# A change to a kernel

A Trainium2 kernel in raw Bass. Each change is traced through the code before it is run; then its result is given, and at the end why.

## The inputs

The reference program's inputs, by name, type and shape:

~~~text
x: float32 [12500, 64]
src: int32 [200000]
dst: int32 [200000]
edge_attr_32: float32 [200000, 32]
edge_type_8: int32 [200000]
edge_weight1: float32 [200000, 1]
L0_gnn_W1n: float32 [64, 128]
L0_gnn_b1n: float32 [128]
L0_gnn_W2n: float32 [128, 64]
L0_gnn_b2n: float32 [64]
L0_gnn_W1e: float32 [32, 64]
L0_gnn_b1e: float32 [64]
L0_gnn_W2e: float32 [64, 64]
L0_gnn_b2e: float32 [64]
L0_gnn_res_w: float32 [1]
L0_gnn_dp_scale: float32 [1]
L0_gnn_gamma: float32 [64]
L0_gnn_beta: float32 [64]
L1_gnn_weight: float32 [4, 64, 64]
L1_gnn_w_comp: float32 [8, 4]
L1_gnn_h_bias: float32 [64]
~~~

## The kernel

This version passes the check below. Parts that the changes do not touch are left out, as marked.

~~~python
import concourse.bass as bass
from concourse import mybir
from contextlib import ExitStack
def kernel_body(
    nc: bass.Bass,
    x: bass.AP,
    src: bass.AP,
    dst: bass.AP,
    edge_attr: bass.AP,
    edge_type: bass.AP,
    edge_weight: bass.AP,
    W1n: bass.AP,
# ... lines 13 to 27 left out
):
    f32 = mybir.dt.float32
    bf16 = mybir.dt.bfloat16
    i32 = mybir.dt.int32
    ALU = mybir.AluOpType
    ACT = mybir.ActivationFunctionType
    AX = mybir.AxisListType
    P = 128
    N, F = x.shape
    E, DE = edge_attr.shape
    R, B = w_comp.shape
    H = W1n.shape[1]
    SLOPE, EPS = 0.1, 1e-5
    assert F == 64 and H == P and DE * 4 == P and B == 4 and 2 * F == P
    NB = -(-N // P)
    LAST_ROWS = N - (NB - 1) * P
    PAIRS = NB // 2
    assert NB == 2 * PAIRS and PAIRS % 2 == 1
    J = 4
    ST = P * J
    FULL = E // ST
    TAIL_P = (E - FULL * ST) // J
    assert TAIL_P * J == E - FULL * ST and 0 < TAIL_P < P
    GROUP = 5
    BODY = 2 * GROUP
    BODIES = FULL // BODY
    assert FULL == BODY * BODIES
    TILES = FULL + 1
    AHEAD = 3
    RC = FULL // P
    R_REST = FULL - RC * P
    node_table = nc.dram_tensor("node_table", (NB * P, F), f32, kind="Internal").ap()
    node_table2 = nc.dram_tensor("node_table2", (NB * P, F), f32, kind="Internal").ap()
    def grouped(a):
        return a[0 : FULL * ST].rearrange("(g s p j) -> g p s j", s=GROUP, p=P, j=J)
    def rest(a):
        return a[FULL * ST : E].rearrange("(p j) -> p j", j=J)
    weight_flat = edge_weight.rearrange("e o -> (e o)")
    attr_groups = edge_attr[0 : FULL * ST, :].rearrange("(g s p j) k -> g p s (j k)", s=GROUP, p=P, j=J)
    attr_rest = edge_attr[FULL * ST : E, :].rearrange("(p j) k -> p (j k)", j=J)
    ctx = ExitStack()
    with ctx:
        def sb(name, shape, dt=f32):
            return ctx.enter_context(nc.sbuf_tensor(name, shape, dt))
        def pb(name, shape, dt=f32):
            return ctx.enter_context(nc.psum_tensor(name, shape, dt))
# ... lines 74 to 81 stand in the diff
        work_i = work[:, :].bitcast(i32)
        at_w = 2 * J * B * F
        is_rel = work[:, at_w : at_w + GROUP * J * R].rearrange("p (e r) -> p e r", r=R)
        at_w += GROUP * J * R
        coef_terms = work[:, at_w : at_w + GROUP * J * B * R].rearrange("p (e b r) -> p e b r", b=B, r=R)
        at_w += GROUP * J * B * R
        onehot_x = work[:, at_w : at_w + J * P].rearrange("p (j n) -> p j n", j=J)
        at_w += J * P
        onehot = work[:, at_w : at_w + 2 * J * P].rearrange("p (r j n) -> p r j n", r=2, j=J)
        dst_rows = work_i[:, 0 : RC * ST].rearrange("p (c e) -> p c e", c=RC)
        dst_rows_r = work_i[0:R_REST, RC * ST : (RC + 1) * ST]
        dst_rows_t = work_i[0:1, (RC + 1) * ST : (RC + 1) * ST + TAIL_P * J]
        at_w = (RC + 2) * ST
        b2e_parts = work[0:1, at_w : at_w + 3 * J * F // 2].bitcast(bf16).rearrange(
            "o (t j f) -> o t j f", t=3, j=J)
        rows = sb("rows", [P, BODY, J, F])
# ... lines 98 to 115 stand in the diff
        b1n_c = sb("b1n_c", [H, 1])
        b1n_low = sb("b1n_low", [H, 1])
        b2n_r = sb("b2n_r", [P, F])
        W1e_d = sb("W1e_d", [P, 2, P])
        W2e_d = sb("W2e_d", [P, P])
        b1e_c = sb("b1e_c", [P, 1])
        b1e_low = sb("b1e_low", [P, 1])
# ... lines 123 to 125 left out
        b2e_3 = sb("b2e_3", [3, J * F], bf16)
        ones_3 = sb("ones_3", [3, P], bf16)
# ... lines 128 to 133 left out
        basis = sb("basis", [P, 2, F])
        wcomp_r = sb("wcomp_r", [P, R, B])
        RCH = RC + 2
# ... lines 137 to 156 stand in the diff
        s_pool = sem("s_pool")
        s_zero = sem("s_zero")
        s_b2e = sem("s_b2e")
        s_b2e3 = sem("s_b2e3")
        s_setup = sem("s_setup")
        s_spans = sem("s_spans")
        s_bcast = sem("s_bcast")
        s_control = sem("s_control")
        s_dve = sem("s_dve")
# ... lines 166 to 181 left out
        gathered = [[sem(f"gathered{l}_{u}") for u in range(BODY)] for l in range(2)]
        transposed = sem("transposed")
        attr_copied = sem("attr_copied")
        mm1_done = sem("mm1_done")
        low_ready = sem("low_ready")
        hid_ready = sem("hid_ready")
# ... lines 188 to 199 stand in the diff
        x_scattered = [sem(f"x_scattered{l}") for l in range(2)]
        x_added = [sem(f"x_added{l}") for l in range(2)]
        centered = sem("centered")
        squared = sem("squared")
        var_ready = sem("var_ready")
        std_ready = sem("std_ready")
# ... lines 206 to 210 left out
        def tile_of(i, u):
            return i * BODY + u
        def slot_of(u):
            return u % BODY
        def half_of(u):
            return (u % BODY) // GROUP
        def uses(i, u):
            return i + (u // BODY) + 1
        def const_loads(sp):
# ... lines 220 to 224 left out
            ld(W1n_d[0:F, 0, :], W1n)
            ld(W1n_d[F:P, 1, :], W1n)
            ld(W2n_s[:], W2n)
            ld(b1n_c[:], b1n.rearrange("(p o) -> p o", o=1))
            ld(b2n_r[:], b2n.rearrange("(o f) -> o f", o=1).to_broadcast([P, F]))
            for pr in range(2):
                for h in range(2):
                    at = (2 * pr + h) * DE
                    ld(W1e_d[at : at + DE, pr, h * F : h * F + F], W1e)
            ld(W2e_d[0:F, 0:F], W2e)
            ld(W2e_d[F:P, F:P], W2e)
            b1e_v = b1e.rearrange("(p o) -> p o", o=1)
            ld(b1e_c[0:F, :], b1e_v)
            ld(b1e_c[F:P, :], b1e_v)
            ld(b2e_f[:], b2e.rearrange("(o f) -> o f", o=1))
            ld(gamma_r[:], gamma.rearrange("(o f) -> o f", o=1).to_broadcast([P, F]))
            ld(beta_r[:], beta.rearrange("(o f) -> o f", o=1).to_broadcast([P, F]))
            ld(hbias_r[:], h_bias.rearrange("(o f) -> o f", o=1).to_broadcast([P, F]))
            ld(res_c[:], res_w.rearrange("(o f) -> o f", o=1).to_broadcast([P, 1]))
            ld(dp_c[:], dp_scale.rearrange("(o f) -> o f", o=1).to_broadcast([P, 1]))
            ld(basis[:], rel_basis.rearrange("(q b) i o -> (b i) q o", q=2))
# ... lines 246 to 251 left out
        NODE_STORES = PAIRS // 2 + 1
        MID_STORES = CHUNKS
        ALL_GATHERS = 16 * J
        @block.sync
        def _(sp):
# ... lines 257 to 262 left out
            sp.dma_start(x_sb[:, cut : NB - 1, :], x_main[:, cut:, :]).then_inc(s_rows, 16)
            sp.dma_start(x_sb[0:LAST_ROWS, NB - 1, :], x[(NB - 1) * P : N, :]).then_inc(s_rows, 16)
# ... lines 265 to 274 left out
            sp.dma_start(b2e_3[:], b2e_parts.rearrange("o t j f -> o t (j f)")).then_inc(s_b2e3, 16)
            def load_group(l, h, g):
# ... lines 277 to 282 left out
                if l == 0:
                    sp.dma_start(attr[:, h, :, :], attr_groups[g]).then_inc(attr_loaded[h], 16)
# ... lines 285 to 291 left out
            def load_tail(l):
                sp.dma_start(src_ix[0:TAIL_P, 0, 0:J], rest(src)).then_inc(src_loaded[l][0], 16)
                sp.dma_start(dst_ix[0:TAIL_P, 0, 0:J], rest(dst)).then_inc(dst_loaded[l][0], 16)
                if l == 0:
                    sp.dma_start(attr[0:TAIL_P, 0, 0, :], attr_rest).then_inc(attr_loaded[0], 16)
                else:
                    sp.dma_start(etype[0:TAIL_P, 0, 0:J], rest(edge_type)).then_inc(type_loaded[0], 16)
                    sp.dma_start(enorm[0:TAIL_P, 0, 0:J], rest(weight_flat)).then_inc(norm_loaded[0], 16)
            def layer_loads(l):
                with sp.Fori(0, BODIES - 1) as i:
                    for h in range(2):
                        sp.wait_ge(msg_ready[l], i * BODY + (h + 1) * GROUP)
                        load_group(l, h, i * 2 + (2 + h))
                sp.wait_ge(msg_ready[l], (BODIES - 1) * BODY + GROUP)
# ... lines 306 to 308 left out
            table_v = node_table[0 : (NB - 2) * P, :].rearrange("(i b p) f -> i p b f", b=4, p=P)
            with sp.Fori(0, PAIRS // 2) as i:
                sp.wait_ge(node_out, i * 2 + 2)
                sp.dma_start(table_v[i], xt_all[:, bass.ds(i * 4, 4), :]).then_inc(table_ready, 16)
            sp.wait_ge(node_out, PAIRS)
            sp.dma_start(
                node_table[(NB - 2) * P :, :].rearrange("(b p) f -> p b f", p=P), xt_all[:, NB - 2 :, :]
            ).then_inc(table_ready, 16)
            layer_loads(0)
            sp.wait_ge(msg_ready[0], TILES)
# ... lines 319 to 327 left out
            for c in range(CHUNKS2):
                sp.wait_ge(normed2, c + 1)
                lo, hi = c * CH2, min((c + 1) * CH2, NB - 1)
# ... lines 331 to 333 left out
            sp.dma_start(out[(NB - 1) * P : N, :], x_sb[0:LAST_ROWS, NB - 1, :]).then_inc(s_out, 16)
            sp.wait_ge(s_out, 16 * (CHUNKS2 + 1))
        @block.gpsimd
        def _(pool):
            nc.gpsimd.memset(W1n_d[:], 0.0).then_inc(s_zero, 1)
            nc.gpsimd.memset(W1e_d[:], 0.0).then_inc(s_zero, 1)
# ... lines 340 to 347 stand in the diff
            ).then_inc(s_pool, 1)
            nc.gpsimd.memset(ones_3[:], 1.0).then_inc(s_pool, 1)
            def stage(q, k):
                pool.wait_ge(s_rows, 16 * 5)
                nc.gpsimd.tensor_copy(
                    x_pair[:, k, :], x_sb[:, bass.ds(q * 2, 2), :].rearrange("p b f -> p (b f)")
# ... lines 354 to 363 left out
            nc.gpsimd.memset(acc0[:], 0.0).then_inc(s_pool, 1)
            nc.gpsimd.memset(acc1[:], 0.0).then_inc(s_pool, 1)
            def gather(l, i, u, slot_used=None):
                table = (node_table, node_table2)[l]
                if slot_used is not None:
                    pool.wait_ge(msg_ready[l], slot_used)
                if (u % GROUP) == 0:
                    pool.wait_ge(src_loaded[l][half_of(u)], uses(i, u) * 16)
                pool.sem_inc(gathers_begun, 1)
                for j in range(J):
                    col = (u % GROUP) * J + j
                    nc.gpsimd.indirect_dma_start(
                        rows[:, slot_of(u), j, :], None, table,
                        bass.IndirectOffsetOnAxis(ap=src_ix[:, half_of(u), col : col + 1], axis=0),
                    ).then_inc(gathered[l][slot_of(u)], 16)
            for l in range(2):
                ready, count = ((table_ready, 16 * NODE_STORES), (table2_ready, 16 * MID_STORES))[l]
                pool.wait_ge(ready, count)
                for u in range(BODY):
                    gather(l, 0, u)
                with pool.Fori(1, BODIES) as i:
                    for u in range(BODY):
                        gather(l, i, u, i * BODY + (u + 1 - BODY))
                gather(l, BODIES, 0, FULL + 1 - BODY)
        @block.scalar
        def _(act):
            act.wait_ge(s_const, 16 * CONST_LOADS)
            nc.scalar.mul(b1n_low[:], b1n_c[:], SLOPE).then_inc(s_setup, 1)
            nc.scalar.mul(b1e_low[:], b1e_c[:], SLOPE).then_inc(s_setup, 1)
            act.wait_ge(s_setup, 2)
            def node_copy(q):
                act.wait_ge(node_T, q + 1)
                nc.scalar.copy(attrT[:], ps_T[:]).then_inc(node_copied, 1)
# ... lines 397 to 403 stand in the diff
                for k in range(2):
                    node_copy(i * 2 + (k + 1))
                    node_lower(i * 2 + k, k)
            node_lower(PAIRS - 1, 0)
            def edge_copy(i, u):
                act.wait_ge(transposed, tile_of(i, u) + 1)
                nc.scalar.copy(attrT[:], ps_T[:]).then_inc(attr_copied, 1)
# ... lines 411 to 426 stand in the diff
            for u in range(BODY + 1):
                step(BODIES - 1, u)
            def square(k, count, cols):
                act.wait_ge(centered, count)
                nc.scalar.activation(work[:, cols], acc0[:, :, :].rearrange("p b f -> p (b f)")[:, cols],
# ... lines 432 to 438 stand in the diff
            for c in range(CHUNKS):
                for norm in range(2):
                    n += 1
                    cols, blocks = chunk(c, CH)
                    square(0, n, cols)
                    root(n, blocks)
            for c in range(CHUNKS2):
                n += 1
                cols, blocks = chunk(c, CH2)
                square(0, n, cols)
                root(n, blocks)
        @block.vector
        def _(dve):
            steps = [0]
            def link(ins):
# ... lines 454 to 461 stand in the diff
            link(nc.vector.tensor_tensor(scale_c[:], res_c[:], dp_c[:], ALU.mult))
            rest_of = b2e_f
            for t in range(3):
                part = b2e_parts[:, t, :, :]
                link(nc.vector.tensor_copy(part, rest_of[:].rearrange("o (j f) -> o j f", j=1).to_broadcast([1, J, F])))
                if t < 2:
                    link(nc.vector.tensor_copy(b2e_up[:], b2e_parts[:, t, 0, :]))
                    link(nc.vector.tensor_tensor(b2e_res[:], rest_of[:], b2e_up[:], ALU.subtract))
                    rest_of = b2e_res
            dve.sem_inc(s_b2e, 1)
            dve.wait_ge(s_rows, 16 * 5)
            for v, op in enumerate((ALU.min, ALU.max)):
# ... lines 474 to 493 stand in the diff
                nc.vector.tensor_tensor(
                    xt_all[:, bass.ds(q * 2, 2), :],
                    ps_o[k][:, 0 : 2 * F].rearrange("p (b f) -> p b f", b=2),
                    b2n_r[:].rearrange("p (o f) -> p o f", o=1).to_broadcast([P, 2, F]),
                    ALU.add,
                ).then_inc(node_out, 1)
            dve.wait_ge(s_b2e3, 16)
            node_hidden(0, 0)
            with dve.Fori(0, PAIRS // 2) as i:
                for k in range(2):
# ... lines 504 to 512 stand in the diff
                s = tile_of(i, u)
                nc.vector.tensor_tensor(
                    rel[:, h, :, :],
                    dst_ix[:, h, :].rearrange("p (s j) -> p s j", j=J),
# ... lines 517 to 610 stand in the diff
                return slice(c * n * F, (c + 1) * n * F), slice(c * n, (c + 1) * n)
            def by_block(ap, n):
                return ap.rearrange("p (b f) -> p b f", f=F)
            def over_features(ap, n):
                return ap.rearrange("p (b o) -> p b o", o=1).to_broadcast([P, n, F])
            def over_blocks(ap, n):
                return ap.rearrange("p (o f) -> p o f", o=1).to_broadcast([P, n, F])
            def center(c, n):
                cols, bl = blocks_of(c, n)
                o = by_block(o_all[:, cols], n)
                link(nc.vector.tensor_reduce(mean[:, bl], o, axis=AX.X, op=ALU.add))
                link(nc.vector.tensor_scalar(mean[:, bl], mean[:, bl], 1.0 / F, None, ALU.mult))
                nc.vector.tensor_tensor(o, o, over_features(mean[:, bl], n), ALU.subtract).then_inc(centered, 1)
            def variance(c, n, count):
                cols, bl = blocks_of(c, n)
                dve.wait_ge(squared, count)
                link(nc.vector.tensor_reduce(var[:, bl], by_block(work[:, cols], n), axis=AX.X, op=ALU.add))
                nc.vector.tensor_scalar(var[:, bl], var[:, bl], 1.0 / F, EPS, ALU.mult, ALU.add).then_inc(
                    var_ready, 1
                )
# ... lines 631 to 644 stand in the diff
                n_norm += 1
                variance(c, CH, n_norm)
                link(by_std(o, c, CH, n_norm, o))
                link(nc.vector.tensor_tensor(o, o, over_blocks(gamma_r[:], CH), ALU.mult))
                link(nc.vector.tensor_tensor(o, o, over_blocks(beta_r[:], CH), ALU.add))
                link(nc.vector.tensor_tensor(o_all[:, cols], o_all[:, cols], x_all[:, cols], ALU.add))
# ... lines 651 to 653 left out
                by_std(o, c, CH, n_norm, by_block(x_all[:, cols], CH)).then_inc(normed, 1)
            def coefficients(i, u, rows_p=P, cols=GROUP * J):
                h = half_of(u)
                dve.wait_ge(type_loaded[h], uses(i, u) * 16)
                link_l(nc.vector.tensor_tensor(
                    is_rel,
                    etype[:, h, :].rearrange("p (e o) -> p e o", o=1).to_broadcast([P, GROUP * J, R]),
                    iota_f[:].rearrange("p (o r) -> p o r", o=1).to_broadcast([P, GROUP * J, R]),
                    ALU.is_equal))
                dve.wait_ge(norm_loaded[h], uses(i, u) * 16)
                link_l(nc.vector.tensor_tensor(
                    is_rel, is_rel,
                    enorm[:, h, :].rearrange("p (e o) -> p e o", o=1).to_broadcast([P, GROUP * J, R]),
                    ALU.mult))
                link_l(nc.vector.tensor_tensor(
                    coef_terms,
# ... lines 670 to 677 stand in the diff
                ins.then_inc(s_link, 1)
# ... lines 679 to 685 stand in the diff
                    scaled[:, ring, :, :, :],
                    rows[:, slot_of(u), :, :].rearrange("p j (o f) -> p j o f", o=1).to_broadcast([P, J, B, F]),
                    coef[:, h, at : at + J, :].rearrange("p j (b o) -> p j b o", o=1).to_broadcast([P, J, B, F]),
                    ALU.mult,
                ).then_inc(msg_ready[1], 1)
            def prepare1(i, u, tail=False):
                if tail:
                    relative_tail(1)
                    coefficients(i, u)
# ... lines 695 to 717 stand in the diff
                o = by_block(o_all[:, cols], CH2)
                dve.wait_ge(transformed, c + 1)
                nc.vector.tensor_tensor(
                    o, by_block(ps_o[c % 2][:, 0 : CH2 * F], CH2), over_blocks(hbias_r[:], CH2), ALU.add
                ).then_inc(bias_added, 1)
                dve.wait_ge(bias_added, c + 1)
                link(nc.vector.scalar_tensor_tensor(
                    o_all[:, cols], o_all[:, cols], 0.0, x_all[:, cols], ALU.max, ALU.add))
                center(c, CH2)
                n_norm += 1
                variance(c, CH2, n_norm)
# ... lines 729 to 735 stand in the diff
                    rows_c = (P, R_REST, 1)[max(0, c - RC + 1)]
                    at = FULL if c == RCH - 1 else c * P
                    last = nc.tensor.matmul(
                        ps_agg[v][:, at : at + rows_c],
                        spans[0:rows_c, c, v : v + 1].to_broadcast([rows_c, P]),
                        ident[0:rows_c, 0:rows_c], start=True, stop=True,
                    )
            last.then_inc(s_bcast, 1)
            def node_transpose(q, k):
                pe.wait_ge(node_staged, q + 1)
                nc.tensor.transpose(ps_T[:], x_pair[:, k, :], ident[:]).then_inc(node_T, 1)
            def node_first(q, k):
# ... lines 748 to 754 stand in the diff
                pe.wait_ge(node_hid, q + 1)
                for b in range(2):
                    last = nc.tensor.matmul(
                        ps_o[k][:, b * F : (b + 1) * F], hid[:, k, b * P : (b + 1) * P], W2n_s[:],
                        start=True, stop=True,
                    )
                last.then_inc(node_mm2, 1)
# ... lines 762 to 777 left out
            further, k_reg, x_done = (pe.alloc_register(f"pe_{n}") for n in ("further", "k", "x_done"))
            def attr_transpose(i, u):
                if u % GROUP == 0:
                    pe.wait_ge(attr_loaded[half_of(u)], uses(i, u) * 16)
                nc.tensor.transpose(ps_T[:], attr[:, half_of(u), u % GROUP, :], ident[:]).then_inc(
                    transposed, 1
                )
            def edge_first(i, u):
# ... lines 786 to 802 stand in the diff
            def sum_by_target(l, hot, bank, ring):
# ... lines 804 to 810 stand in the diff
                    for j in range(J):
                        last = nc.tensor.matmul(
                            bank[:, pr * P : (pr + 1) * P],
                            scaled[:, ring, j, 2 * pr : 2 * pr + 2, :].rearrange("p b f -> p (b f)"),
# ... lines 815 to 841 stand in the diff
            pe.wait_ge(node_out, PAIRS)
# ... lines 843 to 861 stand in the diff
                    pe.wait_ge(bias_added, c - 1)
# ... lines 863 to 869 stand in the diff
_INS = ['x', 'src', 'dst', 'edge_attr_32', 'edge_type_8', 'edge_weight1', 'L0_gnn_W1n', 'L0_gnn_b1n', 'L0_gnn_W2n',
        'L0_gnn_b2n', 'L0_gnn_W1e', 'L0_gnn_b1e', 'L0_gnn_W2e', 'L0_gnn_b2e', 'L0_gnn_res_w', 'L0_gnn_dp_scale',
        'L0_gnn_gamma', 'L0_gnn_beta', 'L1_gnn_weight', 'L1_gnn_w_comp', 'L1_gnn_h_bias']
_OUTS = [((12500, 64), 'float32')]
def kernel(**inputs):
# ... lines 875 to 884 left out
    for i, (shape, dtype) in enumerate(_OUTS):
# ... lines 886 to 891 left out
~~~

## The check

Each version is built for the chip and then run in the instruction-level simulator with its race detector on. The run must end, and the outputs must be finite and agree with the reference within bounds. A version can fail by a data race, a semaphore race, a deadlock, NaN or inf, wrong values, a read of memory that it has not written, or a refusal by the build. The simulator fills memory that was never written with NaN and refuses most reads of bytes that still belong to an earlier tile.

## Change 1, to the kernel above

~~~diff
--- before.py
+++ after.py
@@ -74,8 +74,8 @@
         def sem(name):
             return ctx.enter_context(nc.semaphore(name))
         x_sb = sb("x_sb", [P, NB, F])
-        acc0 = sb("acc0", [P, NB, F])
-        acc1 = sb("acc1", [P, NB, 2, P])
+        acc0 = sb("acc0", [P, NB + 1, F])
+        acc1 = sb("acc1", [P, 2, (NB + 1) * P])
         work = sb("work", [P, NB * F])
         xt_all = work[:, :].rearrange("p (b f) -> p b f", f=F)
         scaled = work[:, 0 : 2 * J * B * F].rearrange("p (r j b f) -> p r j b f", r=2, j=J, b=B)
@@ -98,18 +98,20 @@
         attr = sb("attr", [P, 2, GROUP, J * DE])
         src_ix = sb("src_ix", [P, 2, GROUP * J], i32)
         dst_ix = sb("dst_ix", [P, 2, GROUP * J], i32)
-        etype = sb("etype", [P, 2, GROUP * J], i32)
-        enorm = sb("enorm", [P, 2, GROUP * J])
+        GJ = GROUP * J
+        attr_flat = attr[:, :, :, :].rearrange("p h s k -> p (h s k)")
+        etype = attr_flat[:, 0 : 2 * GJ].bitcast(i32).rearrange("p (h e) -> p h e", h=2)
+        enorm = attr_flat[:, 2 * GJ : 4 * GJ].rearrange("p (h e) -> p h e", h=2)
+        coef = attr_flat[:, 4 * GJ : (4 + 2 * B) * GJ].rearrange("p (h e b) -> p h e b", h=2, b=B)
         rel = sb("rel", [P, 2, GROUP, J])
         rel_x = sb("rel_x", [P, J])
-        x_pair = sb("x_pair", [P, 2, 2 * F])
+        x_pair = rows[:, 0, :, :].rearrange("p (k b) f -> p k (b f)", k=2)
         attrT = sb("attrT", [P, P])
         low = sb("low", [P, 2, 2 * P])
         hid = sb("hid", [P, 2, 2 * P])
-        msg = work[:, 0 : J * F].rearrange("p (j f) -> p j f", j=J)
-        coef = sb("coef", [P, 2, GROUP * J, B])
+        msg = work[:, 0 : 2 * J * F].rearrange("p (r j f) -> p r j f", r=2, j=J)
         ident = sb("ident", [P, P])
-        iota_i = sb("iota_i", [P, P], i32)
+        iota_i = work_i[:, NB * F - P : NB * F]
         iota_f = sb("iota_f", [P, R])
         W1n_d = sb("W1n_d", [P, 2, H])
         W2n_s = sb("W2n_s", [H, F])
@@ -137,20 +139,27 @@
         spans_i = sb("spans_i", [P, RCH, 2], i32)
         spans = sb("spans", [P, RCH, 2])
         base = sb("base", [P, TILES])
-        control = sb("control", [1, TILES, 2], i32)
+        control = sb("control", [1, TILES, 3], i32)
+        turn = work[:, 0:TILES]
+        turn_i = work_i[:, TILES : 2 * TILES]
+        block_i = work_i[0:1, 2 * TILES : 3 * TILES]
+        mask_hi = sb("mask_hi", [P, TILES], bf16)
+        mask_lo = sb("mask_lo", [P, TILES], bf16)
+        part_i = sb("part_i", [P, 1], i32)
+        part_f = sb("part_f", [P, 1])
         CH = 14
         CHUNKS = NB // CH
         CH2 = 7
         CHUNKS2 = NB // CH2
-        mean = sb("mean", [P, NB])
-        var = sb("var", [P, NB])
-        std = sb("std", [P, NB])
-        rstd = sb("rstd", [P, NB])
+        mean = low[:, 0, 0:NB]
+        var = low[:, 1, 0:NB]
         ps_T = pb("ps_T", [P, P])
-        ps_z = [pb(f"ps_z{k}", [P, 512]) for k in range(2)]
+        ps_z = pb("ps_z", [P, 512])
         ps_o = [pb(f"ps_o{k}", [P, 512]) for k in range(2)]
         ps_agg = [pb(f"ps_agg{k}", [P, 512]) for k in range(2)]
+        ps_x = pb("ps_x", [P, 512])
         ps_iota = pb("ps_iota", [P, 512])
+        node_z = [ps_z, ps_x]
         s_const = sem("s_const")
         s_x = sem("s_x")
         s_rows = sem("s_rows")
@@ -188,12 +197,10 @@
         mm2_done = sem("mm2_done")
         msg_ready = [sem("msg_ready"), sem("scaled_ready")]
         rel_ready = [sem(f"rel_ready{l}") for l in range(2)]
-        coef_ready = sem("coef_ready")
         rel_moved = [sem(f"rel_moved{l}") for l in range(2)]
         s_link = sem("s_link")
         gathers_begun = sem("gathers_begun")
         all_added = sem("all_added")
-        onehot_ready = [sem(f"onehot_ready{l}") for l in range(2)]
         scattered = [sem(f"scattered{l}") for l in range(2)]
         added = [sem(f"added{l}") for l in range(2)]
         x_onehot_ready = [sem(f"x_onehot_ready{l}") for l in range(2)]
@@ -340,8 +347,9 @@
             nc.gpsimd.memset(W2e_d[:], 0.0).then_inc(s_zero, 1)
             nc.gpsimd.memset(x_sb[:, NB - 1, :], 0.0).then_inc(s_zero, 1)
             nc.gpsimd.memset(ident[:], 0.0).then_inc(s_pool, 1)
-            nc.gpsimd.iota(iota_i[:], pattern=[[1, P]], base=0, channel_multiplier=0).then_inc(s_pool, 1)
-            pool.wait_ge(s_pool, 2)
+            nc.gpsimd.iota(iota_i, pattern=[[1, P]], base=0, channel_multiplier=0).then_inc(s_pool, 1)
+            nc.gpsimd.iota(part_i[:], pattern=[[0, 1]], base=0, channel_multiplier=1).then_inc(s_pool, 1)
+            pool.wait_ge(s_pool, 3)
             nc.gpsimd.affine_select(
                 out=ident[:], in_=ident[:], compare_op=ALU.not_equal, fill=1.0, base=0,
                 pattern=[[-1, P]], channel_multiplier=1,
@@ -397,7 +405,7 @@
             def node_lower(q, k):
                 act.wait_ge(node_mm1, q + 1)
                 nc.scalar.activation(
-                    low[:, k, :], ps_z[k][:, 0 : 2 * P], ACT.Identity, bias=b1n_low[:], scale=SLOPE
+                    low[:, k, :], node_z[k][:, 0 : 2 * P], ACT.Identity, bias=b1n_low[:], scale=SLOPE
                 ).then_inc(node_low, 1)
             node_copy(0)
             with act.Fori(0, PAIRS // 2) as i:
@@ -411,16 +419,18 @@
             def edge_lower(i, u):
                 act.wait_ge(mm1_done, tile_of(i, u) + 1)
                 nc.scalar.activation(
-                    low[:, 0, :], ps_z[0][:, 0 : 2 * P], ACT.Identity, bias=b1e_low[:], scale=SLOPE
+                    low[:, 0, :], ps_z[:, 0 : 2 * P], ACT.Identity, bias=b1e_low[:], scale=SLOPE
                 ).then_inc(low_ready, 1)
             def step(i, u, last=TILES):
-                if last is None or i * BODY + u + 1 < TILES:
-                    edge_lower(i, u + 1)
                 if last is None or i * BODY + u + 2 < TILES:
-                    edge_copy(i, u + 2)
+                    edge_lower(i, u + 2)
+                if last is None or i * BODY + u + 3 < TILES:
+                    edge_copy(i, u + 3)
             edge_copy(0, 0)
             edge_lower(0, 0)
             edge_copy(0, 1)
+            edge_lower(0, 1)
+            edge_copy(0, 2)
             with act.Fori(0, BODIES - 1) as i:
                 for u in range(BODY):
                     step(i, u, None)
@@ -432,7 +442,7 @@
                                      ACT.Square).then_inc(squared, 1)
             def root(count, blocks):
                 act.wait_ge(var_ready, count)
-                nc.scalar.activation(std[:, blocks], var[:, blocks], ACT.Sqrt).then_inc(std_ready, 1)
+                nc.scalar.activation(var[:, blocks], var[:, blocks], ACT.Sqrt).then_inc(std_ready, 1)
             def chunk(c, n):
                 return slice(c * n * F, (c + 1) * n * F), slice(c * n, (c + 1) * n)
             n = 0
@@ -454,8 +464,10 @@
                 steps[0] += 1
                 ins.then_inc(s_dve, 1)
                 dve.wait_ge(s_dve, steps[0])
-            dve.wait_ge(s_pool, 2)
-            nc.vector.tensor_copy(ps_iota[:, 0:P], iota_i[:])
+            dve.wait_ge(s_pool, 3)
+            for k in range(2):
+                nc.vector.tensor_copy(ps_iota[:, k * P : (k + 1) * P], iota_i)
+            nc.vector.tensor_copy(part_f[:], part_i[:])
             nc.vector.tensor_copy(iota_f[:], iota_i[:, 0:R])
             link(nc.vector.memset(spans_i[:], 0))
             dve.wait_ge(s_const, 16 * CONST_LOADS)
@@ -474,20 +486,25 @@
                 nc.vector.tensor_reduce(spans_i[:, 0:RC, v], dst_rows, axis=AX.X, op=op)
                 nc.vector.tensor_reduce(spans_i[0:R_REST, RC, v : v + 1], dst_rows_r, axis=AX.X, op=op)
                 link(nc.vector.tensor_reduce(spans_i[0:1, RC + 1, v : v + 1], dst_rows_t, axis=AX.X, op=op))
-            link(nc.vector.tensor_scalar(spans_i[:], spans_i[:], 7, None, ALU.logical_shift_right))
             link(nc.vector.tensor_copy(spans[:], spans_i[:]))
-            nc.vector.tensor_tensor(
-                spans[:, :, 1], spans[:, :, 1], spans[:, :, 0], ALU.subtract
-            ).then_inc(s_spans, 1)
+            link(nc.vector.tensor_tensor(spans_i[:, :, 1], spans[:, :, 1], spans[:, :, 0], ALU.subtract))
+            link(nc.vector.tensor_scalar(spans_i[:, :, 1], spans_i[:, :, 1], 7, None, ALU.logical_shift_right))
+            nc.vector.tensor_copy(spans[:, :, 1], spans_i[:, :, 1]).then_inc(s_spans, 1)
             dve.wait_ge(s_bcast, 1)
-            nc.vector.tensor_scalar(base[:], ps_agg[0][:, 0:TILES], float(P), None, ALU.mult)
-            nc.vector.tensor_copy(control[:, :, 0], ps_agg[0][0:1, 0:TILES])
-            nc.vector.tensor_copy(control[:, :, 1], ps_agg[1][0:1, 0:TILES]).then_inc(s_control, 1)
-            dve.wait_ge(s_control, 1)
+            nc.vector.tensor_copy(base[:], ps_agg[0][:, 0:TILES])
+            nc.vector.tensor_copy(control[:, :, 0], ps_agg[1][0:1, 0:TILES]).then_inc(s_control, 1)
+            link(nc.vector.tensor_copy(turn_i, ps_agg[0][:, 0:TILES]))
+            nc.vector.tensor_scalar(block_i, turn_i[0:1, :], 7, None, ALU.logical_shift_right)
+            link(nc.vector.tensor_scalar(turn_i, turn_i, P - 1, None, ALU.bitwise_and))
+            link(nc.vector.tensor_copy(turn, turn_i))
+            nc.vector.tensor_copy(control[:, :, 2], block_i)
+            nc.vector.tensor_scalar(control[:, :, 1], turn[0:1, :], -1.0, float(P), ALU.mult, ALU.add)
+            nc.vector.tensor_scalar(mask_hi[:], turn, part_f[:], None, ALU.is_le)
+            link(nc.vector.tensor_scalar(mask_lo[:], turn, part_f[:], None, ALU.is_gt))
             def node_hidden(q, k):
                 dve.wait_ge(node_low, q + 1)
                 nc.vector.scalar_tensor_tensor(
-                    hid[:, k, :], ps_z[k][:, 0 : 2 * P], b1n_c[:], low[:, k, :], ALU.add, ALU.max
+                    hid[:, k, :], node_z[k][:, 0 : 2 * P], b1n_c[:], low[:, k, :], ALU.add, ALU.max
                 ).then_inc(node_hid, 1)
             def node_store(q, k):
                 dve.wait_ge(node_mm2, q + 1)
@@ -504,9 +521,18 @@
                     node_hidden(i * 2 + (k + 1), 1 - k)
                     node_store(i * 2 + k, k)
             node_store(PAIRS - 1, 0)
-            first, further, k_reg, x_done = (
-                dve.alloc_register(f"dve_{n}") for n in ("first", "further", "k", "x_done")
+            window, further, rotation, first_block = (
+                [dve.alloc_register(f"dve_{name}{n}") for n in range(2)]
+                for name in ("window", "further", "rotation", "first_block")
             )
+            k_reg, x_done = (dve.alloc_register(f"dve_{n}") for n in ("k", "x_done"))
+            def span_of(l, i, u):
+                ring = u % 2
+                regs, cols = (
+                    ([further[ring], rotation[ring], first_block[ring]], slice(0, 3)),
+                    ([further[ring], window[ring]], slice(0, 2)),
+                )[l]
+                dve.reg_load(regs, control[0:1, bass.ds(tile_of(i, u), 1), cols].rearrange("p o v -> p (o v)"))
             def relative(l, i, u):
                 h = half_of(u)
                 dve.wait_ge(dst_loaded[l][h], uses(i, u) * 16)
@@ -517,94 +543,101 @@
                     base[:, bass.ds(s, GROUP)].rearrange("p (s o) -> p s o", o=1).to_broadcast([P, GROUP, J]),
                     ALU.subtract,
                 ).then_inc(rel_ready[l], 1)
+                dve.wait_ge(rel_ready[l], i * 2 + (u // GROUP) + 1)
             def relative_tail(l):
                 dve.wait_ge(dst_loaded[l][0], (BODIES + 1) * 16)
-                link(nc.vector.memset(rel[:, 0, 0, :], -1.0))
+                nc.vector.memset(rel[:, 0, 0, :], -1.0).then_inc(rel_ready[l], 1)
+                dve.wait_ge(rel_ready[l], BODIES * 2 + 1)
                 nc.vector.tensor_tensor(
                     rel[0:TAIL_P, 0, 0, :],
                     dst_ix[0:TAIL_P, 0, 0:J],
                     base[0:TAIL_P, FULL : FULL + 1].to_broadcast([TAIL_P, J]),
                     ALU.subtract,
                 ).then_inc(rel_ready[l], 1)
-            def one_hot(o, r, done, wait, count):
-                dve.wait_ge(wait, count)
-                nc.vector.tensor_tensor(
+                dve.wait_ge(rel_ready[l], BODIES * 2 + 2)
+            def one_hot(l, o, r, ring):
+                at = bass.ds(dve.snap(rotation[ring]), P) if l == 0 else slice(0, P)
+                return nc.vector.tensor_tensor(
                     o,
-                    ps_iota[:, 0:P].rearrange("p (o n) -> p o n", o=1).to_broadcast([P, J, P]),
+                    ps_iota[:, at].rearrange("p (o n) -> p o n", o=1).to_broadcast([P, J, P]),
                     r.rearrange("p (j o) -> p j o", o=1).to_broadcast([P, J, P]),
                     ALU.is_equal,
-                ).then_inc(done, 1)
-            def main_one_hot(l, i, u, ring):
-                group_no = i * 2 + (u // GROUP) + 1
-                one_hot(onehot[:, ring, :, :], rel[:, half_of(u), u % GROUP, :], onehot_ready[l],
-                        rel_ready[l], group_no)
-            def sums_at(l, blk):
-                if l == 0:
-                    return acc0[:, bass.ds(blk, 1), :].rearrange("p o f -> p (o f)")
-                return acc1[:, bass.ds(blk, 1), :, :].rearrange("p o q n -> p (o q n)")
-            width = (F, 2 * P)
+                )
+            def add_window(l, s, ring, k, bank):
+                if l == 1:
+                    w = dve.snap(window[ring])
+                    a = acc1[:, :, bass.ds(w + k * P, P)]
+                    return nc.vector.tensor_tensor(
+                        a, a, bank[:, 0 : 2 * P].rearrange("p (q n) -> p q n", q=2), ALU.add)
+                first = dve.snap(first_block[ring])
+                for b, mask in enumerate((mask_hi, mask_lo)):
+                    a = acc0[:, bass.ds(first + k + b, 1), :].rearrange("p o f -> p (o f)")
+                    last = nc.vector.scalar_tensor_tensor(
+                        a, bank[:, 0:F], mask[:, bass.ds(s, 1)], a, ALU.mult, ALU.add)
+                return last
             def add_sums(l, i, u, bank):
-                s = tile_of(i, u)
-                dve.wait_ge(added[l], s)
-                dve.wait_ge(scattered[l], s + 1)
-                a = sums_at(l, dve.snap(first))
-                nc.vector.tensor_tensor(a, a, bank[:, 0 : width[l]], ALU.add).then_inc(added[l], 1)
-            def extras(l, i, u, bank):
+                dve.wait_ge(scattered[l], tile_of(i, u) + 1)
+                add_window(l, tile_of(i, u), u % 2, 0, bank).then_inc(added[l], 1)
+            def extras(l, i, u):
                 s = tile_of(i, u)
                 dve.reg_mov(k_reg, 0)
-                with dve.While(lambda: dve.snap(k_reg) < dve.snap(further)):
-                    with_prev = rel[:, half_of(u), u % GROUP, :]
-                    dve.wait_ge(added[l], s + 1)
-                    nc.vector.tensor_scalar(with_prev, with_prev, float(P), None, ALU.subtract).then_inc(
-                        rel_moved[l], 1
-                    )
+                with dve.While(lambda: dve.snap(k_reg) < dve.snap(further[u % 2])):
+                    r = rel[:, half_of(u), u % GROUP, :]
+                    dve.wait_ge(added[l], s + 2)
                     dve.reg_add(x_done, x_done, 1)
-                    one_hot(onehot_x, with_prev, x_onehot_ready[l], rel_moved[l], dve.snap(x_done))
+                    nc.vector.tensor_scalar(r, r, float(P), None, ALU.subtract).then_inc(rel_moved[l], 1)
+                    dve.wait_ge(rel_moved[l], dve.snap(x_done))
+                    one_hot(l, onehot_x, r, u % 2).then_inc(x_onehot_ready[l], 1)
                     dve.wait_ge(x_scattered[l], dve.snap(x_done))
-                    a = sums_at(l, dve.snap(first) + dve.snap(k_reg) + 1)
-                    nc.vector.tensor_tensor(a, a, bank[:, 0 : width[l]], ALU.add).then_inc(x_added[l], 1)
+                    add_window(l, s, u % 2, dve.snap(k_reg) + 1, ps_x).then_inc(x_added[l], 1)
                     dve.wait_ge(x_added[l], dve.snap(x_done))
                     dve.reg_add(k_reg, k_reg, 1)
-            def spans_of(i, u):
-                dve.reg_load(
-                    [first, further],
-                    control[0:1, bass.ds(tile_of(i, u), 1), :].rearrange("p o v -> p (o v)"),
-                )
+            def main_one_hot(l, i, u):
+                if u > 0 or not (isinstance(i, int) and i == 0):
+                    dve.wait_ge(added[l], tile_of(i, u))
+                one_hot(l, onehot[:, u % 2, :, :], rel[:, half_of(u), u % GROUP, :], u % 2)
             def edge_hidden(i, u):
                 dve.wait_ge(low_ready, tile_of(i, u) + 1)
                 nc.vector.scalar_tensor_tensor(
-                    hid[:, 0, :], ps_z[0][:, 0 : 2 * P], b1e_c[:], low[:, 0, :], ALU.add, ALU.max
+                    hid[:, 0, :], ps_z[:, 0 : 2 * P], b1e_c[:], low[:, 0, :], ALU.add, ALU.max
                 ).then_inc(hid_ready, 1)
             def message(i, u):
                 dve.wait_ge(gathered[0][slot_of(u)], uses(i, u) * ALL_GATHERS)
                 dve.wait_ge(mm2_done, tile_of(i, u) + 1)
                 nc.vector.tensor_tensor(
-                    msg.rearrange("p j f -> p (j f)"),
-                    ps_o[0][:, 0 : J * F],
+                    msg[:, u % 2, :, :].rearrange("p j f -> p (j f)"),
+                    ps_o[u % 2][:, 0 : J * F],
                     rows[:, slot_of(u), :, :].rearrange("p j f -> p (j f)"),
                     ALU.mult,
                 ).then_inc(msg_ready[0], 1)
-            def step0(i, u, tail=False):
-                spans_of(i, u)
-                if tail and i * BODY + u == FULL:
+            def prepare0(i, u, tail=False):
+                span_of(0, i, u)
+                if tail:
                     relative_tail(0)
                 elif u % GROUP == 0:
                     relative(0, i, u)
-                main_one_hot(0, i, u, 0)
+                main_one_hot(0, i, u)
                 message(i, u)
-                if not (tail and i * BODY + u + 1 >= TILES):
-                    edge_hidden(i, u + 1)
-                add_sums(0, i, u, ps_agg[0])
-                extras(0, i, u, ps_agg[1])
-            dve.wait_ge(s_pool, 6)
+            def step0(i, u, last=None):
+                if last is None or u + 1 <= last:
+                    prepare0(i, u + 1, tail=(last is not None and u + 1 == last))
+                if last is None or u + 2 <= last:
+                    edge_hidden(i, u + 2)
+                add_sums(0, i, u, ps_agg[u % 2])
+                extras(0, i, u)
+            dve.wait_ge(s_pool, 7)
             dve.wait_ge(table_ready, 16 * NODE_STORES)
+            for l in range(2):
+                dve.sem_inc(added[l], 1)
             dve.reg_mov(x_done, 0)
             edge_hidden(0, 0)
+            edge_hidden(0, 1)
+            prepare0(0, 0)
             with dve.Fori(0, BODIES - 1) as i:
                 for u in range(BODY):
                     step0(i, u)
             for u in range(BODY + 1):
-                step0(BODIES - 1, u, tail=True)
+                step0(BODIES - 1, u, last=BODY)
             o_all = acc0[:, :, :].rearrange("p b f -> p (b f)")
             x_all = x_sb[:, :, :].rearrange("p b f -> p (b f)")
             def blocks_of(c, n):
@@ -631,14 +664,14 @@
             def by_std(o, c, n, count, target):
                 cols, bl = blocks_of(c, n)
                 dve.wait_ge(std_ready, count)
-                link(nc.vector.reciprocal(rstd[:, bl], std[:, bl]))
-                return nc.vector.tensor_tensor(target, o, over_features(rstd[:, bl], n), ALU.mult)
+                link(nc.vector.reciprocal(var[:, bl], var[:, bl]))
+                return nc.vector.tensor_tensor(target, o, over_features(var[:, bl], n), ALU.mult)
             n_norm = 0
             for c in range(CHUNKS):
                 cols, bl = blocks_of(c, CH)
                 o = by_block(o_all[:, cols], CH)
                 if c == 0:
-                    dve.wait_ge(added[0], TILES)
+                    dve.wait_ge(added[0], TILES + 1)
                 link(nc.vector.scalar_tensor_tensor(
                     o_all[:, cols], o_all[:, cols], scale_c[:], x_all[:, cols], ALU.mult, ALU.add))
                 center(c, CH)
@@ -670,8 +703,7 @@
                     is_rel.rearrange("p e (o r) -> p e o r", o=1).to_broadcast([P, GROUP * J, B, R]),
                     wcomp_r[:].rearrange("p r b -> p b r").rearrange("p (o b) r -> p o b r", o=1).to_broadcast([P, GROUP * J, B, R]),
                     ALU.mult))
-                nc.vector.tensor_reduce(coef[:, h, :, :], coef_terms, axis=AX.X, op=ALU.add).then_inc(
-                    coef_ready, 1)
+                link_l(nc.vector.tensor_reduce(coef[:, h, :, :], coef_terms, axis=AX.X, op=ALU.add))
             l_steps = dve.alloc_register("dve_link")
             dve.reg_mov(l_steps, 0)
             def link_l(ins):
@@ -679,7 +711,6 @@
                 dve.reg_add(l_steps, l_steps, 1)
                 dve.wait_ge(s_link, dve.snap(l_steps))
             def scale_rows(i, u, ring):
-                dve.wait_ge(coef_ready, i * 2 + (u // GROUP) + 1)
                 dve.wait_ge(gathered[1][slot_of(u)], uses(i, u) * ALL_GATHERS)
                 h, at = half_of(u), (u % GROUP) * J
                 nc.vector.tensor_tensor(
@@ -695,23 +726,25 @@
                 elif u % GROUP == 0:
                     relative(1, i, u)
                     coefficients(i, u)
-                main_one_hot(1, i, u, u % 2)
+                main_one_hot(1, i, u)
                 scale_rows(i, u, u % 2)
             def finish1(i, u):
-                spans_of(i, u)
                 add_sums(1, i, u, ps_agg[u % 2])
-                extras(1, i, u, ps_z[0])
+                extras(1, i, u)
+            link(nc.vector.tensor_copy(control[:, :, 1], base[0:1, :]))
             dve.reg_mov(x_done, 0)
             prepare1(0, 0)
             with dve.Fori(0, BODIES - 1) as i:
                 for u in range(BODY):
+                    span_of(1, i, u)
                     prepare1(i, u + 1)
                     finish1(i, u)
             for u in range(BODY + 1):
+                span_of(1, BODIES - 1, u)
                 if u < BODY:
                     prepare1(BODIES - 1, u + 1, tail=(u + 1 == BODY))
                 finish1(BODIES - 1, u)
-            dve.wait_ge(added[1], TILES)
+            dve.wait_ge(added[1], TILES + 1)
             nc.vector.memset(spans_i[0:1, 0, :], 0).then_inc(all_added, 1)
             for c in range(CHUNKS2):
                 cols, bl = blocks_of(c, CH2)
@@ -729,7 +762,7 @@
                 by_std(o, c, CH2, n_norm, by_block(x_all[:, cols], CH2)).then_inc(normed2, 1)
         @block.tensor
         def _(pe):
-            pe.wait_ge(s_pool, 4)
+            pe.wait_ge(s_pool, 5)
             pe.wait_ge(s_spans, 1)
             for v in range(2):
                 for c in range(RCH):
@@ -748,7 +781,7 @@
                 pe.wait_ge(node_copied, q + 1)
                 for b in range(2):
                     last = nc.tensor.matmul(
-                        ps_z[k][:, b * P : (b + 1) * P], W1n_d[:, b, :], attrT[:], start=True, stop=True
+                        node_z[k][:, b * P : (b + 1) * P], W1n_d[:, b, :], attrT[:], start=True, stop=True
                     )
                 last.then_inc(node_mm1, 1)
             def node_second(q, k):
@@ -786,17 +819,17 @@
                 pe.wait_ge(attr_copied, tile_of(i, u) + 1)
                 for pr in range(2):
                     last = nc.tensor.matmul(
-                        ps_z[0][:, pr * P : (pr + 1) * P], W1e_d[:, pr, :], attrT[:], start=True, stop=True
+                        ps_z[:, pr * P : (pr + 1) * P], W1e_d[:, pr, :], attrT[:], start=True, stop=True
                     )
                 last.then_inc(mm1_done, 1)
             def edge_second(i, u):
                 pe.wait_ge(hid_ready, tile_of(i, u) + 1)
                 nc.tensor.matmul(
-                    ps_o[0][:, 0 : J * F], ones_3[:], b2e_3[:], start=True, stop=False, skip_group_check=True
+                    ps_o[u % 2][:, 0 : J * F], ones_3[:], b2e_3[:], start=True, stop=False, skip_group_check=True
                 )
                 for pr in range(2):
                     last = nc.tensor.matmul(
-                        ps_o[0][:, pr * P : (pr + 1) * P], hid[:, 0, pr * P : (pr + 1) * P], W2e_d[:],
+                        ps_o[u % 2][:, pr * P : (pr + 1) * P], hid[:, 0, pr * P : (pr + 1) * P], W2e_d[:],
                         start=False, stop=(pr == 1), skip_group_check=True,
                     )
                 last.then_inc(mm2_done, 1)
@@ -804,7 +837,7 @@
                 if l == 0:
                     for j in range(J):
                         last = nc.tensor.matmul(
-                            bank[:, 0:F], hot[:, j, :], msg[:, j, :], start=(j == 0), stop=(j == J - 1)
+                            bank[:, 0:F], hot[:, j, :], msg[:, ring, j, :], start=(j == 0), stop=(j == J - 1)
                         )
                     return last
                 for pr in range(2):
@@ -815,27 +848,25 @@
                             hot[:, j, :], start=(j == 0), stop=(j == J - 1),
                         )
                 return last
-            def scatter(l, i, u, ring, bank, bank_x):
-                s = tile_of(i, u)
-                pe.reg_load(further, control[0:1, bass.ds(s, 1), 1:2].rearrange("p o v -> p (o v)"))
-                pe.wait_ge(onehot_ready[l], s + 1)
+            def scatter(l, i, u):
+                s, ring = tile_of(i, u), u % 2
+                pe.reg_load(further, control[0:1, bass.ds(s, 1), 0:1].rearrange("p o v -> p (o v)"))
                 pe.wait_ge(msg_ready[l], s + 1)
-                sum_by_target(l, onehot[:, ring, :, :], bank, ring).then_inc(scattered[l], 1)
+                sum_by_target(l, onehot[:, ring, :, :], ps_agg[ring], ring).then_inc(scattered[l], 1)
                 pe.reg_mov(k_reg, 0)
                 with pe.While(lambda: pe.snap(k_reg) < pe.snap(further)):
                     pe.reg_add(k_reg, k_reg, 1)
                     pe.reg_add(x_done, x_done, 1)
                     pe.wait_ge(x_onehot_ready[l], pe.snap(x_done))
-                    sum_by_target(l, onehot_x, bank_x, ring).then_inc(x_scattered[l], 1)
-            def step0(i, u, tail=False):
-                scatter(0, i, u, 0, ps_agg[0], ps_agg[1])
-                at = i * BODY + u if tail else 0
-                if at + 1 < TILES:
-                    edge_second(i, u + 1)
-                if at + 2 < TILES:
-                    edge_first(i, u + 2)
-                if at + 3 < TILES:
-                    attr_transpose(i, u + 3)
+                    sum_by_target(l, onehot_x, ps_x, ring).then_inc(x_scattered[l], 1)
+            def step0(i, u, last=None):
+                scatter(0, i, u)
+                if last is None or u + 2 <= last:
+                    edge_second(i, u + 2)
+                if last is None or u + 3 <= last:
+                    edge_first(i, u + 3)
+                if last is None or u + 4 <= last:
+                    attr_transpose(i, u + 4)
             pe.reg_mov(x_done, 0)
             pe.wait_ge(s_control, 1)
             pe.wait_ge(s_b2e3, 16)
@@ -843,19 +874,20 @@
             attr_transpose(0, 0)
             edge_first(0, 0)
             attr_transpose(0, 1)
-            edge_second(0, 0)
-            edge_first(0, 1)
-            attr_transpose(0, 2)
+            for u in range(2):
+                edge_second(0, u)
+                edge_first(0, u + 1)
+                attr_transpose(0, u + 2)
             with pe.Fori(0, BODIES - 1) as i:
                 for u in range(BODY):
                     step0(i, u)
             for u in range(BODY + 1):
-                step0(BODIES - 1, u, tail=True)
+                step0(BODIES - 1, u, last=BODY)
             pe.reg_mov(x_done, 0)
             with pe.Fori(0, BODIES) as i:
                 for u in range(BODY):
-                    scatter(1, i, u, u % 2, ps_agg[u % 2], ps_z[0])
-            scatter(1, BODIES, 0, 0, ps_agg[0], ps_z[0])
+                    scatter(1, i, u)
+            scatter(1, BODIES, 0)
             pe.wait_ge(all_added, 1)
             for c in range(CHUNKS2):
                 if c >= 2:
@@ -863,7 +895,7 @@
                 for b in range(CH2):
                     for pr in range(2):
                         last = nc.tensor.matmul(
-                            ps_o[c % 2][:, b * F : (b + 1) * F], acc1[:, c * CH2 + b, pr, :], basis[:, pr, :],
+                            ps_o[c % 2][:, b * F : (b + 1) * F], acc1[:, pr, (c * CH2 + b) * P : (c * CH2 + b + 1) * P], basis[:, pr, :],
                             start=(pr == 0), stop=(pr == 1),
                         )
                 last.then_inc(transformed, 1)
~~~

### Trace

1. Hunks in order.
- acc0 gains a 99th block; acc1 becomes `[P, 2, (NB + 1) * P]`.
- etype, enorm and coef move into attr; x_pair into `rows[:, 0]`; iota_i into the last 128 columns of work; msg gets two rings.
- control gets a third column; turn, turn_i, block_i lie in work; mask_hi, mask_lo, part_i, part_f are new; mean and var lie in low; std and rstd go.
- PSUM: one ps_z, a new ps_x.
- coef_ready and onehot_ready go.
- Pool adds an iota, so s_pool counts shift by one. ACT runs one tile further ahead.
- DVE: spans use the exact minimum; windows start there; layer 0 rotates the one-hot and adds to two blocks by mask.
- added starts at 1. PE runs edge work one tile further ahead.

2. Sizes. NB = 98 and PAIRS = 49. PSUM banks: ps_T, ps_z, two ps_o, two ps_agg, ps_x, ps_iota make 8, as before. In SBUF, acc0 adds 256 B, acc1 1,024 B, and control and the masks 8 B per tile together; removed are 320 + 1,024 + 640 + 512 + 1,568 = 4,064 B. Some allocations are left out, so no total can be formed. A few hundred tiles bring a growth of a few hundred bytes.

3. s_pool. Ident memset 1, iota 2, part_i iota 3, `pool.wait_ge(s_pool, 3)`, affine_select 4, ones_3 5, acc0 6, acc1 7. DVE waits 3 then 7, PE waits 5. The wait for 3 cannot be met by a later increment, since Pool itself waits 3 before affine_select. The counts agree.

4. Setup arithmetic. `spans_i[:, :, 1]` becomes max minus min, shifted by 7, so further = (max − min) >> 7 and windows number further + 1. base is now the minimum itself, below 12500, carried by an fp32 matmul against the identity. Each output has one nonzero term, and both the inputs and the result are fp32, so no rounding appears in the printed lines.

5. RAW inside setup. turn_i is linked. `nc.vector.tensor_scalar(block_i, ...)` has no link, and turn_i is then overwritten in place. VectorE is strict FIFO, and the linked bitwise_and follows block_i, so its count comes after block_i has finished. control column 2, column 1 and mask_hi are followed by the linked mask_lo. Thus the first `dve.reg_load` sees all three columns. Does PE race with columns 1 and 2 after s_control? PE loads `0:1` only, which is column 0, written by the instruction that increments s_control. Different bytes, so no conflict.

6. ps_agg[0] is read for turn_i after s_control. PE's next write to that bank is scatter(0,0,0), which needs `pe.wait_ge(msg_ready[l], s + 1)`, and DVE issues that message long after. Ordered.

7. Rotation. turn = min & 127, rotation = 128 − turn, in 1..128, so the slice ends at most at 256, inside the two iota copies. Partition p matches rel = (p − turn) mod 128. For p ≥ turn the target is in first_block + k, for p < turn in the next one. mask_hi is turn ≤ p, mask_lo turn > p. Correct. Bounds: min + 128k ≤ 12499, so first + k ≤ 97 and the second block ≤ 98, inside 99. In layer 1 the window ends at most at 12499 + 128 = 12627, below 12672.

8. Is the bf16 `mask[:, bass.ds(s, 1)]` legal as a scalar? The Trainium skill lets VectorE read a [P, 1] operand at its own dtype. The instruction has one PSUM tensor, bank, and one SBUF tensor, a. Legal as far as printed.

9. added and acc. Run: added = 1. prepare0(0,0) skips the wait. Step 0: prepare0(0,1) waits 1, add_sums(0) brings 2, extras wait s + 2 = 2. Step 1: prepare tile 2 waits 2. So before add_sums(s) every add through s − 1 has been waited for, and extras end with `dve.wait_ge(x_added[l], ...)`. The final wait is TILES + 1. Holds in layer 1 too, with the sem_inc on both.

10. Removed onehot_ready. The one-hot precedes message or scale_rows on DVE, and PE waits msg_ready from the later instruction; FIFO completion covers the earlier. onehot ring reuse: tile u + 1 writes after add_sums(u − 1) waited scattered ≥ u, and extras waited x_scattered. The same closes msg and scaled.

11. Bank reuse. scatter(u) overwrites ps_agg[u % 2], last read by add_sums(u − 2); msg_ready for u comes after main_one_hot(u), which waits added ≥ u, meaning tiles through u − 2. ps_o[u % 2] is rewritten by edge_second(u + 2) after scatter(u) saw message(u). ps_x is rewritten only after x_onehot_ready, which DVE gives after x_added. BODY is even, so rings keep parity over loop trips.

12. Does edge_hidden(0,1) overwrite hid before edge_second(0,0) has read it? It waits low_ready 2, hence mm1_done 2, hence edge_first(0,1), which PE issues after edge_second(0,0). The Trainium skill states that MATMULs complete in program order, so hid was read. In the loop, prepare0(u + 1) waits mm2_done for u + 1 before edge_hidden(u + 2).

13. Deadlock? DVE at step u needs mm2_done for u + 1 and low_ready for u + 2. PE issued both in step u − 1, or in its preamble for u = 0 (edge_second 0, 1; edge_first 0 to 2; transposes 0 to 3). ACT preamble covers copies 0 to 2 and lowers 0, 1. For tile 10, PE transposes at step 6, needing an attr load released by msg_ready 5, already past. The last body stops at u + 2, u + 3, u + 4 ≤ 10, matching ACT's bounds against TILES. No cycle.

14. rel. The added wait with u = 10 gives i * 2 + 3, the count of the next body's first group. The tail does memset, +1, wait BODIES * 2 + 1, then +2. Halves being prepared and halves used by extras differ at u = 4 and u = 9.

15. Aliases. x_pair: gathers into rows start after table_ready, which follows all node transposes. iota_i: DVE reads it before writing xt_all. turn and block_i lie below b2e_parts, since 3 * TILES is under (RC + 2) * 512. mean and var use low after its last edge_hidden read. The sqrt and reciprocal in place are separated by std_ready and link.

16. attr is reused for etype, enorm and coef. The visible `sp.wait_ge(msg_ready[0], TILES)` implies every transpose is complete. The first layer 1 loads are in left-out lines, but their place is likely after that wait, since the tail still uses half 0 of the shared src_ix. coef is written whole by the linked reduce before scale_rows, replacing coef_ready. The tail reads stale but finite entries, whose rel is −1.

17. Layer 1 registers: `span_of(1, i, u)` loads window from column 1 after the linked copy of base, before finish1 uses that ring. Correct.

18. No fault found. The riskiest new access is the two-block add into acc0 through masks; the added wait in main_one_hot and the 99th block close it. What remains open is unseen space and builder acceptance. The forecast is a pass.

Verdict before the run: it passes the check (chance of passing: 77 in 100).

### Result

The version failed with a data race.

~~~text
RaceCondition: Single-core race (core 0)
WRITE(work) without proper synchronization with prior op READ(work) which is DVE instruction #27, but this WRITE is only synchronized with DVE instructions through #26.
Prior Instruction I-1266 : DVE TensorScalarPtr wait:S[s_dve]>=15 out=[dt.int32@work_set+782:[[6272, 1], [1, 391]]] in=[dt.int32@work_set+391:[[6272, 1], [1, 391]], 7] op0=AluOpType.logical_shift_right reverse0=False op1=AluOpType.bypass reverse1=False apply_transpose=False is_tensor_scalar_addr=False is_scalar_tensor_tensor=False is_tensor_tensor_scan=False negate_second_output=False 
Current Instruction I-1267 : DVE TensorScalarPtr out=[dt.int32@work_set+391:[[6272, 128], [1, 391]]] in=[dt.int32@work_set+391:[[6272, 128], [1, 391]], 127] op0=AluOpType.bitwise_and reverse0=False op1=AluOpType.bypass reverse1=False apply_transpose=False is_tensor_scalar_addr=False is_scalar_tensor_tensor=False is_tensor_tensor_scan=False negate_second_output=False  update:S[s_dve]++1
~~~

## Trying a fix

Both numbers belong to DVE: the earlier read is #27, and the write is synchronized only through #26. I-1266 is `block_i`, reading `turn_i` (work columns 391 to 781, partition 0) without a link. I-1267 is the bitwise_and that overwrites all of `turn_i` in place. The last wait, `s_dve` >= 15, covers the copy into `turn_i`, not that read. Step 5 took queue order for completion; the link on the bitwise_and comes after its own write. `block_i` needs a completed increment before it. The same slip stands at the tail: `prepare0(10)` and `prepare1(10)` wait for `added` >= FULL, which leaves out the add of tile FULL - 1. The last `add_sums` then reads and writes the accumulator with no wait on it unless `extras` loops. A wait in `add_sums` covers both layers.

~~~diff
--- before.py
+++ after.py
@@ -495,5 +495,5 @@
             nc.vector.tensor_copy(control[:, :, 0], ps_agg[1][0:1, 0:TILES]).then_inc(s_control, 1)
             link(nc.vector.tensor_copy(turn_i, ps_agg[0][:, 0:TILES]))
-            nc.vector.tensor_scalar(block_i, turn_i[0:1, :], 7, None, ALU.logical_shift_right)
+            link(nc.vector.tensor_scalar(block_i, turn_i[0:1, :], 7, None, ALU.logical_shift_right))
             link(nc.vector.tensor_scalar(turn_i, turn_i, P - 1, None, ALU.bitwise_and))
             link(nc.vector.tensor_copy(turn, turn_i))
@@ -577,4 +577,5 @@
                 return last
             def add_sums(l, i, u, bank):
+                dve.wait_ge(added[l], tile_of(i, u) + 1)
                 dve.wait_ge(scattered[l], tile_of(i, u) + 1)
                 add_window(l, tile_of(i, u), u % 2, 0, bank).then_inc(added[l], 1)
~~~

The link makes the read of `turn_i` complete before its overwrite, and `link` counts itself, so later counts follow. `added` starts at 1 and holds s + 1 after tile s - 1, so the new wait is reachable, even at s = 0, and orders the final two adds in both layers. No memory is added. The remaining risk is another hidden fault, such as the strided writes of `control` beside PE's reads of column 0, or a left-out line. Chance of passing: 82 in 100.

The patched version passed the check.

The run confirms the two hunks together; neither was tested alone, and the patched version was not run on a chip. The link cures the reported pair. No run reported the tail fault, so the wait in `add_sums` rests on the code. At tiles before the last it asks for the count that `main_one_hot` for the next tile already waited for, so it adds order only at the last tile. No part of the change is given up.

## Why change 1 failed

The deciding rule comes from the message: on VectorE, a write over bytes that an earlier compute instruction of the same engine reads must be ordered by a wait or an explicit drain, and issue order does not count. Before the change `turn_i` and `block_i` did not exist, so there was no such pair.

The tail rests on a companion rule: on VectorE, a read-modify-write needs a wait or an explicit drain that covers the previous one on the same bytes. `add_sums` used to supply it itself with `dve.wait_ge(added[l], s)`, which the change removed.

Harm of the first pair on a chip is unclear. The Trainium skill's VectorE page measures stale data for a same-engine read-after-write, and says an instruction that is not held may start before the pipe empties. Strict FIFO for VectorE's queue is stated on the PSUM page.

The trace in hindsight. Step 5 met the exact line and closed it with "VectorE is strict FIFO, and the linked bitwise_and follows block_i, so its count comes after block_i has finished". That count orders later readers of `block_i`, not the write of the `bitwise_and` itself. The body of `link`, with `dve.wait_ge(s_dve, steps[0])` after the increment, showed this.

Step 9 is also false: "before add_sums(s) every add through s − 1 has been waited for". It checked the steps that prepare a following tile and carried the result over to the last tile, where `step0` and the layer 1 loop prepare nothing. The wait on `scattered` does not fill the gap, since the message or scaled rows that release that scatter are issued before the previous add. What is left open is a read-after-write, the kind that the VectorE page measures as stale. Step 18 repeats the error where it says that the wait in `main_one_hot` closes the two-block add into acc0.

To carry over. When a change adds a DVE instruction that overwrites bytes, in place or not, check that every earlier DVE compute instruction that reads those bytes is covered by a wait or an explicit drain before that write, since a link on the write itself comes too late. Where a wait rides on preparing the next tile, check the last tile, which prepares none.
